# A change to a kernel

A Trainium2 kernel in Tile. Each change is traced through the code before it is run; then its result is given, and at the end why.

## The inputs

From the reference program:

~~~python
kernel_name = 'mk_conv_preact_d4_conv_nchw128_c5f77c'
~~~

The reference program's inputs, by name, type and shape:

~~~text
x: float32 [8, 128, 56, 56]
L0_conv_W_qkv: float32 [128, 384]
L0_conv_b_qkv: float32 [384]
L0_conv_lepe_w: float32 [128, 1, 3, 3]
L0_conv_lepe_b: float32 [128]
L0_conv_W_o: float32 [128, 128]
L0_conv_b_o: float32 [128]
L1_conv_gamma: float32 [128]
L1_conv_beta: float32 [128]
L1_conv_w_in: float32 [256, 128]
L1_conv_b_in: float32 [256]
L1_conv_w_ih: float32 [512, 256]
L1_conv_b_ih: float32 [512]
L1_conv_w_hh: float32 [512, 512]
L1_conv_b_hh: float32 [512]
L1_conv_w_out: float32 [128, 512]
L1_conv_b_out: float32 [128]
L2_conv_w3: float32 [128, 128, 3, 3]
L2_conv_w1: float32 [128, 128]
L2_conv_b: float32 [128, 128]
L3_conv_w1: float32 [128, 128, 3, 3]
L3_conv_w2: float32 [128, 128, 3, 3]
L3_conv_gamma1: float32 [128]
L3_conv_beta1: float32 [128]
L3_conv_mean1: float32 [128]
L3_conv_var1: float32 [128]
L3_conv_gamma2: float32 [128]
L3_conv_beta2: float32 [128]
L3_conv_mean2: float32 [128]
L3_conv_var2: float32 [128]
~~~

## The kernel

This version passes the check below. Parts that the changes do not touch are left out, as marked.

~~~python
import itertools
from contextlib import ExitStack
import numpy as np
import concourse.bass as bass
import concourse.tile as tile
from concourse import mybir
from concourse._compat import with_exitstack
F32 = mybir.dt.float32
I32 = mybir.dt.int32
U32 = mybir.dt.uint32
AF = mybir.ActivationFunctionType
ALU = mybir.AluOpType
AX = mybir.AxisListType
PSUM = bass.MemoryType.PSUM
P = 128
B = 8
HW = 56
NPX = HW * HW
NW = 7
WS = 8
NWIN = NW * NW
WPX = WS * WS
BLK = NW * WPX
NBLK = NPX // BLK
# ... lines 25 to 27 left out
KI, KH = RIN // P, RH // P
PW = HW + 2
EPS = 1e-5
NCH = 17
TC = 186
LEAD = NCH * TC - NPX
WARM = 56
CL = P // 4
VECTORS = (("gamma", 1), ("beta", 1), ("b_in", KI), ("b_ih", KH), ("b_hh", KH), ("b_out", 1))
SEAM = 4e-6
@with_exitstack
def conv_stack_kernel(ctx: ExitStack, tc: tile.TileContext, a: dict, out: bass.AP):
    nc = tc.nc
    const = ctx.enter_context(tc.tile_pool(name="const", bufs=1))
    xpool = ctx.enter_context(tc.tile_pool(name="x", bufs=1))
    small = ctx.enter_context(tc.tile_pool(name="small", bufs=2))
    dram = ctx.enter_context(tc.tile_pool(name="dram", bufs=1, space=bass.MemoryType.DRAM))
    X = xpool.tile([P, B, NPX], F32, name="X")
    xkeep = dram.tile([B, P, NPX], F32, name="xkeep")
    def load_const(name, shape, pool=None):
# ... lines 48 to 50 left out
    def load_x(b, lo, hi, engine):
        cols = slice(lo * BLK, hi * BLK)
        engine.dma_start(X[:, b, cols], a["x"][b][:, cols])
    for lo, hi in ((0, 2), (2, 4), (4, 6), (6, 7)):
# ... lines 55 to 58 left out
    root = const.tile([P, 1], F32, name="root")
# ... lines 60 to 62 left out
    def inv_std(var, n, name):
        sd = small.tile([P, n], F32, name=f"sd_{name}", tag=f"sd{n}")
        nc.scalar.activation(sd, var, AF.Sqrt, bias=eps)
# ... lines 66 to 68 left out
    def channel_stats(b, mv, name):
        st = small.tile([P, NBLK, 6], F32, name=f"st_{name}", tag="st")
        for i in range(NBLK):
            nc.vector.bn_stats(st[:, i, :], X[:, b, i * BLK : (i + 1) * BLK])
        nc.vector.bn_aggr(mv, st.rearrange("p i s -> p (i s)"))
    def group_stats(mean, var, n, psum, tag, name):
        pm = psum.tile([P, n], F32, name=f"pm_{name}", tag=tag)
        nc.tensor.matmul(pm, gavg, mean, start=True, stop=True)
        gm = small.tile([P, n], F32, name=f"gm_{name}", tag=f"gm{n}")
# ... lines 78 to 86 left out
    def group_norm(b, psum, tag, name, mv=None):
        if mv is None:
            mv = small.tile([P, 2], F32, name=f"mv_{name}", tag="mv")
            channel_stats(b, mv, name)
        gm, _, pv = group_stats(mv[:, 0:1], mv[:, 1:2], 1, psum, tag, name)
        _, r = inv_std(pv, 1, name)
        return gm, r
    keep = ctx.enter_context(tc.tile_pool(name="keep", bufs=1))
    broken = keep.tile([1, 1], I32, name="broken")
    held = keep.tile([P, KH * (NCH - 1) * B // 16], F32, name="held")
    between = ExitStack()
    samp = between.enter_context(tc.tile_pool(name="samp", bufs=2))
    with ExitStack() as l0:
# ... lines 100 to 119 left out
        for lo, hi in ((0, 4), (4, 7)):
# ... lines 121 to 140 left out
        qs, ks, selrs, v3s, lepes, os_, st1, norms = {}, {}, {}, {}, {}, {}, {}, {}
        later, tails = [], []
        def fill(pe, end=None, scalar=False):
# ... lines 144 to 154 left out
        def measure(b):
            st = norms[b] = {}
            mv = small.tile([P, 2], F32, name=f"mv0_{b}", tag="mv0", bufs=3)
            stt = small.tile([P, NBLK, 6], F32, name=f"st0_{b}", tag="st0", bufs=3)
            def stats(i):
                nc.vector.bn_stats(stt[:, i, :], X[:, b, i * BLK : (i + 1) * BLK])
                if i == NBLK - 1:
                    nc.vector.bn_aggr(mv, stt.rearrange("p i s -> p (i s)"))
            def mean_mm():
                st["pm"] = psum([P, 1], f"pm0_{b}")
                nc.tensor.matmul(st["pm"], gavg, mv[:, 0:1], start=True, stop=True)
            def mean_end():
                st["gm"] = small.tile([P, 1], F32, name=f"gm0_{b}", tag="gm0", bufs=4)
                nc.vector.tensor_copy(st["gm"], st["pm"])
                d = small.tile([P, 1], F32, name=f"d0_{b}", tag="d0")
                nc.vector.tensor_sub(d, mv[:, 0:1], st["gm"])
                st["e"] = small.tile([P, 1], F32, name=f"e0_{b}", tag="e0")
                nc.vector.tensor_mul(st["e"], d, d)
                nc.vector.tensor_add(st["e"], st["e"], mv[:, 1:2])
            def var_mm():
                st["pv"] = psum([P, 1], f"pv0_{b}")
                nc.tensor.matmul(st["pv"], gavg, st["e"], start=True, stop=True)
            def first_root():
                sd = small.tile([P, 1], F32, name="sd0", tag="sd1")
# ... lines 179 to 181 left out
                st["off"] = small.tile([P, 1], F32, name="off", tag="off", bufs=1)
                nc.vector.tensor_scalar(st["off"], st["gm"], st["r"], -1.0, ALU.mult, ALU.mult)
# ... lines 184 to 197 left out
        def preparation(b):
            st = norms.pop(b)
            xm = samp.tile([P, NWIN], F32, name=f"xm_{b}", tag="xm", bufs=1)
            first = samp.tile([P, NWIN, WPX], F32, name="vp_first", tag="kT") if b == 0 else None
# ... lines 202 to 209 left out
                    nc.vector.tensor_scalar(dst, src, st["gm"], st["r"], ALU.subtract, ALU.mult)
            def sums(i):
                wins = slice(i * NW, (i + 1) * NW)
                nc.vector.tensor_reduce(xm[:, wins], xw[:, wins, :], AX.X, ALU.add)
            def normal(i):
                normalise(i)
                sums(i)
# ... lines 217 to 266 left out
                    nc.tensor.matmul(st["pw"][:, s], wqkv[:, s * P : (s + 1) * P], xm, start=True, stop=True)
# ... lines 268 to 271 left out
                    nc.vector.tensor_scalar(t, st["pw"][:, s], mul, bias, ALU.mult, ALU.add)
# ... lines 273 to 297 left out
        def queries(b, i):
# ... lines 299 to 302 left out
            def end():
# ... lines 304 to 309 left out
        def neighbours(b, i):
            t = strip.tile([3 * CL, 4, (WS + 2) * PW], F32, name=f"v3_{b}_{i}", tag="v3", bufs=1)
            flat = vimg[b % 2].rearrange("(g c) u v -> c g (u v)", c=CL)
# ... lines 313 to 318 left out
        def depthwise(b, i):
            st = {}
            def mm():
                rows = v3s.pop((b, i)).rearrange("p g (u v) -> p g u v", v=PW)
# ... lines 323 to 329 left out
            def end():
# ... lines 331 to 340 left out
        def project(b, i):
            st, cols = {}, slice(i * BLK, (i + 1) * BLK)
            def mm():
                st["py"] = ps_p.tile([P, BLK], F32, name=f"py_{b}_{i}", tag="pp")
# ... lines 345 to 347 left out
            def end():
                nc.vector.scalar_tensor_tensor(X[:, b, cols], st["py"], bo, X[:, b, cols], ALU.add, ALU.add)
                later.append(lambda: nc.gpsimd.dma_start(xkeep[b][:, cols], X[:, b, cols]))
                tails.append(stats)
            def stats():
                if i == 0:
                    st1[b] = small.tile([P, NBLK, 6], F32, name=f"st1_{b}", tag="st1")
                nc.vector.bn_stats(st1[b][:, i, :], X[:, b, cols])
                if i == NW - 1:
                    nc.vector.bn_aggr(mv1[:, b, :], st1[b].rearrange("p i s -> p (i s)"))
# ... lines 358 to 474 left out
        END, FIRST = B * NWIN // 2, -2
        LIGHT, ONE, LONG = range(3)
        MANY = 11
# ... lines 478 to 482 left out
        def job(ready, due, get, scalar=False, size=ONE, name=None, behind=()):
# ... lines 484 to 488 left out
        ET = mybir.EngineType
        order = l0.enter_context(ExitStack())
        order.enter_context(tc.manual_schedule(engines={ET.PE, ET.Activation, ET.DVE, ET.Pool}))
# ... lines 492 to 499 left out
        stats, mean, var = made[measure, 0] = measure(0)
# ... lines 501 to 507 left out
        _, keys, image, pixels, means, route, normalise, sums = made[preparation, 0] = preparation(0)
# ... lines 509 to 527 left out
        def second():
# ... lines 529 to 544 left out
        for b in range(1, B):
            at = [FIRST + 1] * NBLK if b == 1 else [pair_of(b - 2, 0) + i for i in range(NBLK)]
# ... lines 547 to 554 left out
            at = [pair_of(b - 1, i * NW) - 6 for i in range(NBLK)]
            if b == 1:
                at = [max(t, 2 + 2 * i) for i, t in enumerate(at)]
# ... lines 558 to 569 left out
        for p in range(FIRST, END + 6):
# ... lines 571 to 573 left out
            one = next((t for t in ready if not t[4]), None)
            if long:
                one, two = one if len(ready) > MANY else None, long
            else:
                two = next((t for t in ready if t is not one), None)
# ... lines 579 to 630 left out
        for p in range(FIRST, END + 6):
            now, then = 0 <= p < END, 0 <= p + 1 < END
            one, two, light = (t and t[3]() for t in plan[p])
# ... lines 634 to 664 left out
        for _ in range(n):
            nc.tensor.matmul(t, gavg, gavg, start=True, stop=True)
    with ExitStack() as l1:
        c1 = l1.enter_context(tc.tile_pool(name="c1", bufs=1))
        pre = ExitStack()
        ps_1 = pre.enter_context(tc.tile_pool(name="ps_1", bufs=1, space=PSUM))
        whh, wih, win_t, wout = weights
        at = np.cumsum([0] + [n for _, n in VECTORS])
        gamma, beta, bin_, bih, bhh, bout = (vecs[:, lo:hi] for lo, hi in zip(at, at[1:]))
        borders = pre.enter_context(ExitStack())
        borders.enter_context(tc.manual_schedule(engines={mybir.EngineType.PE}))
# ... lines 676 to 684 left out
        gm, d, pv = group_stats(mean, var, B, ps_1, "pa", "l1")
        warm(14, ps_1, "pa")
        sd, r = inv_std(pv, B, "l1")
# ... lines 688 to 700 left out
        vb = c1.tile([P, 1], F32, name="vb1")
# ... lines 702 to 710 left out
        row = fast.enter_context(tc.tile_pool(name="row", bufs=2))
        ps_r = fast.enter_context(tc.tile_pool(name="ps_r", bufs=2, space=PSUM))
        ps_a = fast.enter_context(tc.tile_pool(name="ps_a", bufs=2, space=PSUM))
        def pieces(t):
            c = 0 if t >= LEAD else 1
            at = c * TC + t - LEAD
# ... lines 717 to 723 left out
        def stats(j):
            nc.vector.bn_stats(st2[:, j, :], tiles[j])
# ... lines 726 to 731 left out
        def prepare(s):
            xn = row.tile([P, 2, NCH, B], F32, name=f"xn_{s}", tag="xn")
            engine = nc.gpsimd if s else nc.vector
            for t in range(2):
                c, src = pieces(pixel(s) + t)
                if c:
                    nc.gpsimd.memset(xn[:, t, :c], 0.0)
                nc.gpsimd.tensor_tensor(
                    xn[:, t, c:], src,
                    ctr.rearrange("p (o b) -> p o b", o=1).broadcast_to((P, NCH - c, B)), ALU.subtract,
                )
                engine.tensor_tensor(
                    xn[:, t, c:], xn[:, t, c:],
                    scl.rearrange("p (o b) -> p o b", o=1).broadcast_to((P, NCH - c, B)), ALU.mult,
                )
            inp = row.tile([P, KI, 2, NCH, B], F32, name=f"inp_{s}", tag="inp")
            for m in range(KI):
                pi = ps_a.tile([P, 2, NCH, B], F32, name=f"pi_{s}_{m}", tag="pi")
                nc.tensor.matmul(pi, win_t[:, m * P : (m + 1) * P], xn, start=True, stop=True)
                th = row.tile([P, 2, NCH, B], F32, name=f"th_{s}_{m}", tag="th")
                nc.scalar.activation(th, pi, AF.Tanh, bias=bine[:, m : m + 1])
                nc.vector.scalar_tensor_tensor(
                    inp[:, m], pi, bine[:, m : m + 1], th, ALU.add, ALU.subtract,
                )
            return inp
# ... lines 757 to 760 left out
        def step(s, x, prev, hs, between=None):
            ps = [ps_r.tile([P, 2, NCH, B], F32, name=f"ps_{s}_{f}", tag=f"ps{f}") for f in range(2)]
            fresh = known(s) is None
# ... lines 764 to 777 left out
            if s < WARM:
                g = row.tile([P, KH, NCH, B], F32, name=f"gk_{s}", tag="gk", bufs=4)
                for m in range(KH):
                    nc.vector.tensor_scalar(g[:, m], ps[m // 2][:, m % 2], bg[:, m : m + 1], None, ALU.add)
# ... lines 782 to 785 left out
            for f in range(2):
                if prev:
                    mm(f, (2, 3), True)
                if fresh:
                    for i in range(2):
                        m = 2 * f + i
                        nc.scalar.activation(hs[f][:, s % 2, i], ps[f][:, i], AF.Tanh, bias=bg[:, m : m + 1])
                else:
                    v = row.tile([P, 2, NCH, B], F32, name=f"v_{s}_{f}", tag=f"v{f}")
                    nc.vector.tensor_tensor(v, ps[f], x[:, 2 * f : 2 * f + 2], ALU.add)
                    nc.scalar.activation(hs[f][:, s % 2], v, AF.Tanh)
        def outputs(s, hs):
            po = ps_a.tile([P, 2, NCH, B], F32, name=f"po_{s}", tag="po")
            def part(ks):
                for k in ks:
                    nc.tensor.matmul(po, wout[:, k, :], hs[k // 2][:, :, k % 2], start=(k == 0), stop=(k == KH - 1))
            def end():
                part((2, 3))
                for t in range(2):
                    c, dst = pieces(pixel(s) + t)
                    nc.vector.scalar_tensor_tensor(dst, po[:, t, c:], bout, dst, ALU.add, ALU.add)
            return [lambda: part((0, 1)), end]
        with tc.manual_schedule(engines={mybir.EngineType.PE}):
            END = WARM + TC
            x, prev, todo = prepare(0), None, []
            done = cuts[1:-1]
            for s in range(0, END, 2):
                hs = [row.tile([P, 2, 2, NCH, B], F32, name=f"hs{f}_{s}", tag=f"hs{f}", bufs=3) for f in range(2)]
                for t in range(2):
                    if known(s) is not None:
                        x = recall(s + t)
                    if todo:
                        todo.pop(0)()
                    step(s + t, x, hs if t else prev, hs)
                    if t == 0 and s + 2 < END and known(s + 2) is None:
                        nxt = prepare(s + 2)
# ... lines 822 to 824 left out
                if done and s >= WARM and pixel(s) > done[0] + 1:
                    stats(len(cuts) - 2 - len(done))
                    if len(done) == 1:
                        stats(len(cuts) - 2)
                    done.pop(0)
                x, prev = nxt, hs
                if s >= WARM:
                    todo = outputs(s, hs)
                if s + 2 == WARM:
                    first = [row.tile([P, 2, 2, NCH, B], F32, name=f"first{f}", tag=f"hs{f}", bufs=3) for f in range(2)]
                    for f in range(2):
                        nc.vector.tensor_copy(first[f][:, 1, :, 1:, :], hs[f][:, 1, :, : NCH - 1, :])
                        nc.gpsimd.memset(first[f][:, 1, :, 0, :], 0.0)
                        nc.gpsimd.tensor_copy(seam[:, 2 * f : 2 * f + 2], hs[f][:, 1, :, : NCH - 1, :])
                    prev = first
# ... lines 840 to 842 left out
            for j in range(len(tiles) - 2, len(tiles)):
                stats(j)
# ... lines 845 to 851 left out
        while part.shape[1] > held.shape[1]:
            half = part.shape[1] // 2
            out_ = part[:, :half] if half > held.shape[1] else held
            nc.gpsimd.tensor_tensor(out_, part[:, :half], part[:, half:], ALU.mult)
            part = out_
        nc.scalar.activation(root, prev[1][:, 1, 1, 0, 0:1], AF.Sqrt, bias=eps, scale=0.0)
        fast.close()
    between.close()
    def convolutions(held=None):
        with ExitStack() as l2:
            c2 = l2.enter_context(tc.tile_pool(name="c2", bufs=1))
            few = l2.enter_context(tc.tile_pool(name="few", bufs=2))
            ps_g = l2.enter_context(tc.tile_pool(name="ps_g", bufs=2, space=PSUM))
            def padded(pool, name, shape):
                p = pool.tile(shape, F32, name=name, tag=name)
                if len(shape) == 3:
                    nc.gpsimd.memset(p[:, 0:PW:PW - 1, :], 0.0)
                    nc.gpsimd.memset(p[:, :, 0:PW:PW - 1], 0.0)
                else:
                    nc.gpsimd.memset(p[:, :, 0:PW:PW - 1, :], 0.0)
                return p
            pad3 = padded(c2, "pad3", [P, PW, PW])
            p2 = ExitStack()
            pool2 = p2.enter_context(tc.tile_pool(name="pool2", bufs=1))
            ps_c = p2.enter_context(tc.tile_pool(name="ps_c", bufs=4, space=PSUM))
            pads = [pad3, padded(pool2, "pad2", [P, PW, PW])]
            g3 = pool2.tile([3 * CL, 4, PW * PW], F32, name="g3")
# ... lines 879 to 883 left out
            nc.sync.dma_start(m1, a["m1"])
            bmat = pool2.tile([P, P], F32, name="bmat")
            nc.sync.dma_start(bmat, a["L2_conv_b"])
            bsum = few.tile([P, 1], F32, name="bsum")
            bnv = few.tile([P, 2, 4], F32, name="bnv")
            for k in range(2):
                for v, n in enumerate(("gamma", "beta", "mean", "var")):
                    nc.sync.dma_start(
                        bnv[:, k, v : v + 1], a[f"L3_conv_{n}{k + 1}"].rearrange("(p o) -> p o", o=1)
                    )
            bns = few.tile([P, 2, 2], F32, name="bns")
            bn = [(bns[:, k, 0:1], bns[:, k, 1:2]) for k in range(2)]
            rows3 = g3.rearrange("p r (u v) -> p r u v", v=PW)
            CH = (0, 10, 18, 34, 50, PW)
            class Norm:
                def __init__(self, b, name, st=None):
                    self.b, self.name = b, name
                    self.mv = few.tile([P, 2], F32, name=f"mv_{name}", tag="mv2", bufs=3)
                    self.st = few.tile([P, NBLK, 6], F32, name=f"st_{name}", tag="st2") if st is None else st
                    self.known = st is not None
                def stats(self, i):
                    if not self.known:
                        nc.vector.bn_stats(self.st[:, i, :], X[:, self.b, i * BLK : (i + 1) * BLK])
                    if i == NBLK - 1:
                        nc.vector.bn_aggr(self.mv, self.st.rearrange("p i s -> p (i s)"))
                def mean_mm(self):
                    self.pm = ps_g.tile([P, 1], F32, name=f"pm_{self.name}", tag="pg")
                    nc.tensor.matmul(self.pm, gavg, self.mv[:, 0:1], start=True, stop=True)
                def mean_end(self):
                    self.gm = few.tile([P, 1], F32, name=f"gm_{self.name}", tag="gm2")
                    nc.vector.tensor_copy(self.gm, self.pm)
                    self.e = few.tile([P, 1], F32, name=f"e_{self.name}", tag="e2")
                    nc.vector.tensor_sub(self.e, self.mv[:, 0:1], self.gm)
                    nc.vector.tensor_mul(self.e, self.e, self.e)
                    nc.vector.tensor_add(self.e, self.e, self.mv[:, 1:2])
                def var_mm(self):
                    self.pv = ps_g.tile([P, 1], F32, name=f"pv_{self.name}", tag="pg")
                    nc.tensor.matmul(self.pv, gavg, self.e, start=True, stop=True)
# ... lines 922 to 931 stand in the diff
                        X[:, self.b, (lo - 1) * HW : (hi - 1) * HW].rearrange("p (u v) -> p u v", v=HW),
                        self.gm, self.r, ALU.subtract, ALU.mult,
                    )
            def spread(b, c):
                flat = pads[b % 2].rearrange("p u v -> p (u v)")
                lo, hi = CH[c] * PW, CH[c + 1] * PW
                for r in range(4):
                    for k in range(3):
                        n = hi - lo - k
                        dst = g3[k * CL : (k + 1) * CL, r, lo : lo + n]
                        src = flat[r * CL : (r + 1) * CL, lo + k : lo + k + n]
                        if r == k:
                            nc.scalar.copy(dst, src)
                        else:
                            (nc.sync, nc.gpsimd)[(r + k) % 2].dma_start(dst, src)
            pcs = {}
            def within(n):
                i = n % NBLK
                pcs[n] = ps_c.tile([P, WS, HW], F32, name=f"pc2_{n}", tag="pc")
                for dy in range(3):
                    for r in range(4):
                        nc.tensor.matmul(
                            pcs[n][r * CL : (r + 1) * CL], w3[:, dy, r, :],
                            rows3[:, r, i * WS + dy : i * WS + dy + WS, :HW], start=(dy == 0), stop=False,
                        )
            def between(n):
                b, i = divmod(n, NBLK)
                nc.tensor.matmul(
                    pcs[n], w1, pads[b % 2][:, 1 + i * WS : 1 + (i + 1) * WS, 1 : 1 + HW], start=False, stop=True
                )
            def add(n):
                b, i = divmod(n, NBLK)
                cols = slice(i * BLK, (i + 1) * BLK)
                nc.vector.scalar_tensor_tensor(
                    X[:, b, cols], pcs.pop(n).rearrange("p u v -> p (u v)"), bsum, X[:, b, cols], ALU.add, ALU.add
                )
# ... lines 968 to 983 stand in the diff
                    ga, be, me, va = (bnv[:, k, v : v + 1] for v in range(4))
                    sd = few.tile([P, 1], F32, name=f"sdb{k}", tag="sdb")
                    nc.scalar.activation(sd, va, AF.Sqrt, bias=eps)
                    nc.vector.reciprocal(sc, sd)
                    nc.vector.tensor_mul(sc, sc, ga)
                    nc.vector.tensor_mul(sh, me, sc)
                    nc.vector.tensor_sub(sh, be, sh)
            def judge():
                ones = few.tile([P, 1], F32, name="ones")
                worst = few.tile([P, 1], F32, name="worst")
                def gather():
                    nc.vector.memset(ones, 1.0)
                    nc.vector.tensor_reduce(worst, held, AX.X, ALU.min)
                def count():
                    pn = ps_g.tile([1, 1], F32, name="pn", tag="pg")
                    nc.tensor.matmul(pn, worst, ones, start=True, stop=True)
                    nc.vector.tensor_scalar(broken, pn, P - 0.5, None, ALU.is_lt)
                return gather, count
            ET = mybir.EngineType
            weights, verdict = [], None
            norms = [Norm(0, "l2_0", known if held is not None else None), Norm(1, "l2_1")]
            with ExitStack() as order:
                if held is not None:
                    order.enter_context(tc.manual_schedule(engines={ET.PE, ET.Activation, ET.DVE, ET.Pool}))
                for i in range(NBLK):
                    norms[0].stats(i)
                warm(8, ps_g, "pg")
                norms[0].mean_mm()
                norms[0].mean_end()
                norms[0].var_mm()
                warm(26, ps_g, "pg")
                norms[1].stats(0)
                norms[0].root()
                for c in range(5):
                    norms[0].normal([c])
                    spread(0, c)
                nc.vector.tensor_mul(w1, w1, m1)
                nc.vector.tensor_reduce(bsum, bmat, AX.X, ALU.add)
                for i in range(1, NBLK):
                    norms[1].stats(i)
                for n in range(B * NBLK):
                    b, i = divmod(n, NBLK)
                    if i == 0 and b + 2 <= B:
                        norms.append(Norm((b + 2) % B, f"l2_{b + 2}"))
                    then = norms[b + 1]
                    within(n)
                    if i == 1:
                        then.mean_mm()
                        then.mean_end()
                    if i == 2:
                        then.var_mm()
                        then.root()
                    if n % 2:
                        between(n - 1)
                        between(n)
                        add(n - 1)
                        add(n)
                    if i == 3:
                        then.normal([0, 1])
                        then.normal([2])
                        then.normal([3, 4])
                    if b + 1 < B:
                        for c in {3: (0, 1), 4: (2,), 6: (3, 4)}.get(i, ()):
                            spread(b + 1, c)
                    if b + 2 <= B:
                        norms[b + 2].stats(i)
                    if held is not None and b == 1 and i in (3, 5):
                        verdict = verdict or judge()
                        verdict[i == 5]()
                    if (b, i) == (1, 4):
                        batch_norms()
                    if i == 0 and b in (1, 3):
                        weights.append(transformed(f"w{(b + 1) // 2}c_t"))
                    if 1 <= b <= 4 and i >= 3:
                        for f in weights[-1][1][i - 3 + 4 * ((b - 1) % 2) :][:1]:
                            f()
            (ua, _), (ub, _) = weights
# ... lines 1061 to 1145 stand in the diff
    with tc.If(flag > 0):
        for b in range(B):
            nc.sync.dma_start(X[:, b, :], xkeep[b])
        with ExitStack() as l1:
            c1 = l1.enter_context(tc.tile_pool(name="c1b", bufs=1))
            sequential_rnn(tc, a, X, c1, *rnn_weights(nc, c1, a), bine, bg, bout, ctr, scl)
        convolutions()
def rnn_weights(nc, pool, a):
    win_t = pool.tile([P, RIN], F32, name="win_t")
    nc.sync.dma_start(win_t, a["w_in_t"])
    wih = pool.tile([P, KI, RH], F32, name="wih")
    nc.sync.dma_start(wih, a["w_ih_t"].rearrange("(k p) h -> p k h", p=P))
    whh = pool.tile([P, KH, RH], F32, name="whh")
    nc.sync.dma_start(whh, a["w_hh_t"].rearrange("(k p) h -> p k h", p=P))
    wout = pool.tile([P, KH, P], F32, name="wout")
    nc.sync.dma_start(wout, a["w_out_t"].rearrange("(k p) o -> p k o", p=P))
    return win_t, wih, whh, wout
def sequential_rnn(tc, a, X, c1, win_t, wih, whh, wout, bine, bg, bout, ctr, scl):
    nc = tc.nc
    with ExitStack() as st:
        seq = st.enter_context(tc.tile_pool(name="seq", bufs=1))
        row = st.enter_context(tc.tile_pool(name="seqrow", bufs=2))
        ps_r = st.enter_context(tc.tile_pool(name="sps_r", bufs=1, space=PSUM))
        ps_h = st.enter_context(tc.tile_pool(name="sps_h", bufs=1, space=PSUM))
        ps_a = st.enter_context(tc.tile_pool(name="sps_a", bufs=2, space=PSUM))
        _sequential_rnn(tc, a, X, seq, row, ps_r, ps_h, ps_a, win_t, wih, whh, wout, bine, bg, bout, ctr, scl)
def _sequential_rnn(tc, a, X, c1, row, ps_r, ps_h, ps_a, win_t, wih, whh, wout, bine, bg, bout, ctr, scl):
    nc = tc.nc
    xg = [c1.tile([P, HW, KH, B], F32, name=f"xg{i}", tag=f"xg{i}") for i in range(2)]
    hs = [
        [c1.tile([P, HW, 2, 32], F32, name=f"hs{i}{f}", tag=f"hs{i}{f}") for f in range(2)]
        for i in range(2)
    ]
    for h in hs[0] + hs[1]:
        nc.gpsimd.memset(h, 0.0)
    hsum = c1.tile([P, B], F32, name="hsum")
    nc.sync.dma_start(hsum, a["hsum"])
    RB = HW * B
    uid = itertools.count()
    def gate_inputs(off, dst):
        u = next(uid)
        state = {}
        def norm():
            xn = row.tile([P, HW, B], F32, name=f"xn_{u}", tag="xn")
            view = xn.rearrange("p t b -> p b t")
            nc.gpsimd.tensor_tensor(
                view, X[:, :, bass.ds(off, HW)],
                ctr.rearrange("p (b o) -> p b o", o=1).broadcast_to((P, B, HW)), ALU.subtract,
            )
            nc.gpsimd.tensor_tensor(
                xn, xn, scl.rearrange("p (o b) -> p o b", o=1).broadcast_to((P, HW, B)), ALU.mult
            )
            state["xn"] = xn.rearrange("p t b -> p (t b)")
            state["inp"] = row.tile([P, KI, RB], F32, name=f"inp_{u}", tag="inp")
        def shrink(m):
            pi = ps_a.tile([P, RB], F32, name=f"pi_{u}_{m}", tag="pa")
            nc.tensor.matmul(pi, win_t[:, m * P : (m + 1) * P], state["xn"], start=True, stop=True)
            th = row.tile([P, RB], F32, name=f"th_{u}_{m}", tag="th")
            nc.scalar.activation(th, pi, AF.Tanh, bias=bine[:, m : m + 1])
            nc.vector.scalar_tensor_tensor(
                state["inp"][:, m, :], pi, bine[:, m : m + 1], th, ALU.add, ALU.subtract
            )
        def gate_mm(m, k):
            if k == 0:
                state[m] = ps_a.tile([P, HW, B], F32, name=f"pg_{u}_{m}", tag="pa")
# ... lines 1211 to 1215 left out
            if k == KI - 1:
                nc.scalar.activation(dst[:, :, m, :], state[m], AF.Identity, bias=bg[:, m : m + 1])
        steps = [norm] + [lambda m=m: shrink(m) for m in range(KI)]
        steps += [lambda m=m, k=k: gate_mm(m, k) for m in range(KH) for k in range(KI)]
        return steps
    def outputs(off, h):
        u = next(uid)
        state = {}
        def mm(k):
            if k == 0:
                state["po"] = ps_a.tile([P, HW, B], F32, name=f"po_{u}", tag="pa")
            nc.tensor.matmul(state["po"], wout[:, k, :], h[k // 2][:, :, k % 2, :B], start=(k == 0), stop=(k == KH - 1))
            if k == KH - 1:
                xr = X[:, :, bass.ds(off, HW)]
                nc.vector.scalar_tensor_tensor(
                    xr, state["po"].rearrange("p t b -> p b t"), bout, xr, ALU.add, ALU.add
                )
        return [lambda k=k: mm(k) for k in range(KH)]
    def recur(i, between):
        u = next(uid)
        todo = list(between)
        every = HW / max(1, len(todo))
        for t in range(HW):
            src, at = (hs[i], t - 1) if t else (hs[1 - i], HW - 1)
            pa = [ps_r.tile([P, RH // 2], F32, name=f"pa_{u}_{t}_{f}", tag=f"pa{f}") for f in range(2)]
            for f in range(2):
                for k in range(KH):
                    nc.tensor.matmul(
                        pa[f][32 * k : 32 * k + 32, :], src[k // 2][:, at, k % 2, :],
# ... lines 1245 to 1255 left out
            while todo and (len(between) - len(todo)) * every <= t:
                todo.pop(0)()
        for step in todo:
            step()
    def row_pair(off, last):
        recur(0, gate_inputs(off + HW, xg[1]))
        recur(1, outputs(off, hs[0]) + ([] if last else gate_inputs(off + 2 * HW, xg[0])))
        for step in outputs(off + HW, hs[1]):
# ... lines 1264 to 1266 left out
    npair = HW // 2
    with tc.For_i(0, npair - 1, 1) as i:
        row_pair(i * (2 * HW), False)
    row_pair((npair - 1) * 2 * HW, True)
ORDER = np.arange(P).reshape(CL, 4).T.reshape(P)
def _layouts(inputs):
    g = {k: np.asarray(v) for k, v in inputs.items()}
    ch = np.arange(P)
    one = np.float32
# ... lines 1276 to 1278 left out
    lepe = np.zeros((3, CL, 3, 4, CL), one)
# ... lines 1280 to 1282 left out
    a = {
# ... lines 1284 to 1293 left out
        "ident": np.eye(P, dtype=one),
        "gavg": (ORDER[:, None] // 4 == ORDER[None, :] // 4).astype(one) / one(4),
        "hmask": (ch[:, None] // 16 % 2 == np.arange(2)[None, :]).astype(one),
        "own": (ch[:, None] // 64 == ch[None, :] // 16 % 2).astype(one),
        "hsum": (ch[:, None] % 32 == np.arange(B)[None, :]).astype(one),
        "m1": (~same).astype(one),
# ... lines 1300 to 1314 left out
def kernel(**inputs):
# ... lines 1316 to 1319 left out
    for name, v in _layouts(inputs).items():
        arrays[f"in_{name}_dram"] = v
        aps[name] = nc.dram_tensor(f"in_{name}_dram", v.shape, mybir.dt.from_np(v.dtype), kind="ExternalInput").ap()
# ... lines 1323 to 1328 left out
~~~

## The check

Each version is built for the chip and then run in the instruction-level simulator with its race detector on. The run must end, and the outputs must be finite and agree with the reference within bounds. A version can fail by a data race, a semaphore race, a deadlock, NaN or inf, wrong values, a read of memory that it has not written, or a refusal by the build. The simulator fills memory that was never written with NaN and refuses most reads of bytes that still belong to an earlier tile. Tile gives a tile its slot at its first write; tiles of one tag take their slots in the order in which the code first writes them, while other ready work may be reordered; a deadlock over slots is found when the kernel is built.

## Change 1, to the kernel above

~~~diff
--- before.py
+++ after.py
@@ -922,10 +922,12 @@
                 def root(self):
                     self.sd = few.tile([P, 1], F32, name=f"sd_{self.name}", tag="sd2")
                     nc.scalar.activation(self.sd, self.pv, AF.Sqrt, bias=eps)
+                def invert(self):
+                    self.r = few.tile([P, 1], F32, name=f"r_{self.name}", tag="r2")
+                    nc.vector.reciprocal(self.r, self.sd)
                 def normal(self, cs):
                     if cs[0] == 0:
-                        self.r = few.tile([P, 1], F32, name=f"r_{self.name}", tag="r2")
-                        nc.vector.reciprocal(self.r, self.sd)
+                        self.invert()
                     lo, hi = max(CH[cs[0]], 1), min(CH[cs[-1] + 1], PW - 1)
                     nc.vector.tensor_scalar(
                         pads[self.b % 2][:, lo:hi, 1 : 1 + HW],
@@ -968,16 +970,23 @@
             def transformed(name):
                 w = pool2.tile([P, 9, P], F32, name=f"t_{name}", tag="t")
                 nc.sync.dma_start(w, a[name])
-                u = c2.tile([P, 3, 4, P], F32, name=f"u_{name}", tag=f"u_{name}")
-                g = w.rearrange("p (y x) o -> p y x o", x=3)
-                one, two = u[:, :, 1, :], u[:, :, 2, :]
+                u = c2.tile([P, 3, 6, P], F32, name=f"u_{name}", tag=f"u_{name}")
+                g = w.rearrange("p (y x) o -> p x y o", x=3)
+                at = u.rearrange("p y k o -> p k y o")
+                dve = nc.vector
+                def first():
+                    dve.tensor_scalar(at[:, 0], g[:, 0], 0.25, None, ALU.mult)
+                    dve.tensor_copy(at[:, 5], g[:, 2])
                 return u, [
-                    lambda: nc.vector.tensor_copy(u[:, :, 0, :], g[:, :, 0, :]),
-                    lambda: nc.vector.tensor_copy(u[:, :, 3, :], g[:, :, 2, :]),
-                    lambda: nc.vector.tensor_add(two, g[:, :, 0, :], g[:, :, 2, :]),
-                    lambda: nc.vector.tensor_add(one, two, g[:, :, 1, :]),
-                    lambda: nc.vector.tensor_sub(two, two, g[:, :, 1, :]),
-                    lambda: nc.vector.tensor_scalar(u[:, :, 1:3, :], u[:, :, 1:3, :], 0.5, None, ALU.mult),
+                    first,
+                    lambda: dve.tensor_add(at[:, 2], g[:, 0], g[:, 2]),
+                    lambda: dve.tensor_add(at[:, 1], at[:, 2], g[:, 1]),
+                    lambda: dve.tensor_sub(at[:, 2], at[:, 2], g[:, 1]),
+                    lambda: dve.scalar_tensor_tensor(at[:, 4], g[:, 2], 4.0, g[:, 0], ALU.mult, ALU.add),
+                    lambda: dve.scalar_tensor_tensor(at[:, 3], g[:, 1], 2.0, at[:, 4], ALU.mult, ALU.add),
+                    lambda: dve.scalar_tensor_tensor(at[:, 4], g[:, 1], -2.0, at[:, 4], ALU.mult, ALU.add),
+                    lambda: (dve.tensor_scalar(at[:, 1:3], at[:, 1:3], -1.0 / 6, None, ALU.mult),
+                             dve.tensor_scalar(at[:, 3:5], at[:, 3:5], 1.0 / 24, None, ALU.mult)),
                 ]
             def batch_norms():
                 for k, (sc, sh) in enumerate(bn):
@@ -1061,85 +1070,146 @@
             p2.close()
             c3 = l2.enter_context(tc.tile_pool(name="c3", bufs=1))
             blk = l2.enter_context(tc.tile_pool(name="blk", bufs=2))
-            ps_w = l2.enter_context(tc.tile_pool(name="ps_w", bufs=3, space=PSUM))
-            H2 = HW // 2
-            va = padded(c3, "va", [P, 4, PW, H2])
-            vb = padded(c3, "vb", [P, 4, PW, H2])
+            ps_w = l2.enter_context(tc.tile_pool(name="ps_w", bufs=2, space=PSUM))
+            RB, H4 = 14, HW // 4
+            NB = HW // RB
+            CUT = (1, 2 + RB, 2 + 2 * RB, 2 + 3 * RB, PW - 1)
+            va = padded(c3, "va", [P, 6, PW, H4])
+            vb = padded(c3, "vb", [P, 6, PW, H4])
             edges = []
             for i in range(2):
-                e = c3.tile([P, WS, PW], F32, name=f"edge{i}", tag=f"edge{i}")
+                e = c3.tile([P, RB, PW], F32, name=f"edge{i}", tag=f"edge{i}")
                 nc.gpsimd.memset(e[:, :, 0:PW:PW - 1], 0.0)
                 edges.append(e)
-            def column_sums(v, rows, img):
-                d = [img[:, :, k : k + 2 * H2 - 1 : 2] for k in range(4)]
-                nc.gpsimd.tensor_tensor(v[:, 0, rows, :], d[0], d[2], ALU.subtract)
-                nc.vector.tensor_tensor(v[:, 1, rows, :], d[1], d[2], ALU.add)
-                nc.vector.tensor_tensor(v[:, 2, rows, :], d[2], d[1], ALU.subtract)
-                nc.gpsimd.tensor_tensor(v[:, 3, rows, :], d[1], d[3], ALU.subtract)
-            def conv3(u, v, i, name):
-                pc = ps_w.tile([P, 4, 256], F32, name=name, tag="pw")
-                m = [pc[:, k, : WS * H2].rearrange("p (y x) -> p y x", x=H2) for k in range(4)]
-                for k in (1, 2, 0, 3):
+            def column_sums(v, lo, img, name, quick=False):
+                n = img.shape[1]
+                rows = slice(lo, lo + n)
+                low, high = (img[:, :, k : k + HW].rearrange("p r (t k) -> p k r t", k=4) for k in (0, 2))
+                ab, ce, fg = (
+                    blk.tile([P, 2, RB + 1, H4], F32, name=f"{k}_{name}", tag=k, bufs=1 + (k == "ce"))[:, :, :n]
+                    for k in ("ab", "ce", "fg")
+                )
+                other = nc.vector if quick else nc.gpsimd
+                def differences():
+                    nc.vector.scalar_tensor_tensor(ab, low[:, 1:3], -4.0, high[:, 1:3], ALU.mult, ALU.add)
+                    other.tensor_tensor(ce, high[:, 1:3], low[:, 1:3], ALU.subtract)
+                    nc.gpsimd.tensor_tensor(fg, low[:, 0:4:3], high[:, 0:4:3], ALU.subtract)
+                    other.tensor_tensor(v[:, 1, rows], ab[:, 1], ab[:, 0], ALU.add)
+                    other.tensor_tensor(v[:, 2, rows], ab[:, 1], ab[:, 0], ALU.subtract)
+                def ends():
+                    for k, m in ((3, 2.0), (4, -2.0)):
+                        nc.vector.scalar_tensor_tensor(v[:, k, rows], ce[:, 0], m, ce[:, 1], ALU.mult, ALU.add)
+                    nc.vector.scalar_tensor_tensor(v[:, 0, rows], fg[:, 0], 4.0, ce[:, 1], ALU.mult, ALU.add)
+                    nc.vector.scalar_tensor_tensor(v[:, 5, rows], ce[:, 0], -4.0, fg[:, 1], ALU.mult, ALU.subtract)
+                return differences, ends
+            def products(u, v, i, name):
+                pc = ps_w.tile([P, 3, 2, 256], F32, name=name, tag="pw")
+                for k, (bank, half) in ((1, (0, 0)), (3, (0, 1)), (2, (1, 0)), (4, (1, 1)), (0, (2, 0)), (5, (2, 1))):
                     for dy in range(3):
                         nc.tensor.matmul(
-                            m[k], u[:, dy, k, :], v[:, k, i * WS + dy : i * WS + dy + WS, :],
-                            start=(dy == 0), stop=(dy == 2),
+                            pc[:, bank, half, : RB * H4].rearrange("p (y x) -> p y x", x=H4), u[:, dy, k, :],
+                            v[:, k, i * RB + dy : i * RB + dy + RB, :], start=(dy == 0), stop=(dy == 2),
                         )
-                c = blk.tile([P, WS, H2], F32, name=f"c_{name}", tag="c")
-                nc.scalar.copy(c, m[1])
-                t = blk.tile([P, 2, WS, H2], F32, name=f"t_{name}", tag="t")
-                nc.vector.tensor_tensor(t[:, 0], c, m[2], ALU.add)
-                nc.vector.tensor_tensor(t[:, 1], c, m[2], ALU.subtract)
-                y = blk.tile([P, WS, H2, 2], F32, name=f"y_{name}", tag="yy")
-                nc.vector.tensor_tensor(y[:, :, :, 0], t[:, 0], m[0], ALU.add)
-                nc.vector.tensor_tensor(y[:, :, :, 1], t[:, 1], m[3], ALU.subtract)
+                return pc
+            def outputs(pc, name):
+                shape = [P, 2, RB * H4]
+                m = [pc[:, k, :, : RB * H4] for k in range(3)]
+                c, c2_, s, d, w = (blk.tile(shape, F32, name=f"{k}_{name}", tag=k) for k in ("c", "cc", "s", "d", "w"))
+                nc.scalar.copy(c, m[0])
+                nc.scalar.copy(c2_, m[1])
+                nc.vector.tensor_tensor(s, c, m[1], ALU.add)
+                nc.gpsimd.tensor_tensor(d, c, c2_, ALU.subtract)
+                nc.gpsimd.tensor_tensor(w[:, 0], s[:, 0], s[:, 1], ALU.add)
+                y = blk.tile([P, RB, H4, 4], F32, name=f"y_{name}", tag="y", bufs=3)
+                at = y.rearrange("p y x o -> p o (y x)")
+                nc.vector.scalar_tensor_tensor(at[:, 2], s[:, 1], 4.0, s[:, 0], ALU.mult, ALU.add)
+                nc.vector.scalar_tensor_tensor(at[:, 1], d[:, 1], 2.0, d[:, 0], ALU.mult, ALU.add)
+                nc.vector.scalar_tensor_tensor(w[:, 1], d[:, 1], 8.0, d[:, 0], ALU.mult, ALU.add)
+                nc.vector.tensor_tensor(at[:, 0:4:3], w, m[2], ALU.add)
                 return y.rearrange("p y x o -> p y (x o)")
-            def shift(b, gm, r):
-                sh = small.tile([P, 1], F32, name=f"sh_{b}", tag="sh")
-                nc.vector.tensor_mul(sh, gm, r)
-                nc.vector.tensor_sub(sh, bn[1][1], sh)
-                return dict(r=r, sh=sh)
-            def prepare(b):
-                end = {}
-                mv = small.tile([P, 2], F32, name=f"mv3_{b}", tag="mv")
-                def norm():
-                    gm, r = group_norm(b, ps_g, "pg", f"l3_{b}", mv)
-                    nc.vector.tensor_scalar(
-                        pad3[:, 1 : 1 + HW, 1 : 1 + HW], X[:, b, :].rearrange("p (u v) -> p u v", v=HW),
-                        gm, r, ALU.subtract, ALU.mult,
-                    )
-                    end.update(shift(b, gm, r))
-                half = HW // 2
-                sums = lambda y: column_sums(va, slice(1 + y, 1 + y + half), pad3[:, 1 + y : 1 + y + half, :])
-                stats = lambda: channel_stats(b, mv, f"l3_{b}")
-                return end, [stats, norm, lambda: sums(0), lambda: sums(half)]
-            def layer3(b, end):
-                then, steps = prepare(b + 1) if b + 1 < B else (None, [])
-                for i in range(NBLK):
-                    y = conv3(ua, va, i, f"pc3a_{b}_{i}")
-                    mid = edges[(b * NBLK + i) % len(edges)]
+            def shift(norm):
+                off = few.tile([P, 1], F32, name=f"off_{norm.name}", tag="off")
+                nc.vector.tensor_scalar(off, norm.gm, norm.r, -1.0, ALU.mult, ALU.mult)
+                sh = few.tile([P, 1], F32, name=f"sh_{norm.name}", tag="sh")
+                nc.vector.tensor_add(sh, bn[1][1], off)
+                norm.off, norm.sh = off, sh
+            def normal(norm, k):
+                lo, hi = CUT[k], CUT[k + 1]
+                nc.scalar.activation(
+                    pad3[:, lo:hi, 1 : 1 + HW],
+                    X[:, norm.b, (lo - 1) * HW : (hi - 1) * HW].rearrange("p (u v) -> p u v", v=HW),
+                    AF.Identity, bias=norm.off, scale=norm.r,
+                )
+            waiting = []
+            def settle():
+                for f in waiting:
+                    f()
+                waiting.clear()
+            def into_va(name, k, quick=False):
+                return column_sums(va, CUT[k], pad3[:, CUT[k] : CUT[k + 1], :], f"{name}_{k}", quick)
+            def layer3(b, norm, begin):
+                then = Norm(b + 1, f"l3_{b + 1}") if b + 1 < B else None
+                for i in range(NB):
+                    name = f"pc3a_{b}_{i}"
+                    pc = products(ua, va, i, name)
+                    if then and i == 2:
+                        then.mean_mm()
+                    if then and i == 3:
+                        then.var_mm()
+                    for f in begin.get(i, ()):
+                        f()
+                    y = outputs(pc, name)
+                    mid = edges[i % 2]
                     nc.scalar.activation(mid[:, :, 1 : 1 + HW], y, AF.Relu, bias=bn[0][1], scale=bn[0][0])
-                    column_sums(vb, slice(1 + i * WS, 1 + (i + 1) * WS), mid)
-                    if i == NBLK - 2 and steps:
-                        steps.pop(0)()
-                for i in range(NBLK):
-                    cols = slice(i * BLK, (i + 1) * BLK)
-                    y = conv3(ub, vb, i, f"pc3b_{b}_{i}")
-                    u = blk.tile([P, WS, HW], F32, name=f"u_{b}_{i}", tag="u")
-                    nc.scalar.activation(u, y, AF.Identity, bias=end["sh"], scale=bn[1][0])
-                    u = u.rearrange("p u v -> p (u v)")
-                    nc.vector.scalar_tensor_tensor(u, X[:, b, cols], end["r"], u, ALU.mult, ALU.add)
-                    y = blk.tile([P, BLK], F32, name=f"y_{b}_{i}", tag="y")
-                    nc.vector.scalar_tensor_tensor(y, u, 0.0, X[:, b, cols], ALU.max, ALU.add)
-                    nc.sync.dma_start(out[b][:, cols], y)
-                    if steps:
-                        steps.pop(0)()
+                    settle()
+                    first, second = column_sums(vb, 1 + i * RB, mid, name)
+                    if then and i == 0:
+                        for k in range(4):
+                            then.stats(k)
+                    first()
+                    waiting.append(second)
+                    if then and i == 1:
+                        for k in range(4, NBLK):
+                            then.stats(k)
+                    if then and i == 2:
+                        then.mean_end()
+                    if then and i == 3:
+                        then.root()
+                        then.invert()
+                        shift(then)
+                        normal(then, 0)
+                        normal(then, 1)
+                for i in range(NB):
+                    name = f"pc3b_{b}_{i}"
+                    pc = products(ub, vb, i, name)
+                    y = outputs(pc, name)
+                    nc.scalar.activation(y, y, AF.Identity, bias=norm.sh, scale=bn[1][0])
+                    settle()
+                    if then:
+                        first, second = into_va(f"va_{b}", i)
+                        first()
+                        waiting.append(second)
+                        if i < 2:
+                            normal(then, i + 2)
+                    flat, cols = y.rearrange("p u v -> p (u v)"), slice(i * RB * HW, (i + 1) * RB * HW)
+                    def residual(flat=flat, cols=cols):
+                        nc.vector.scalar_tensor_tensor(flat, X[:, b, cols], norm.r, flat, ALU.mult, ALU.add)
+                        nc.vector.scalar_tensor_tensor(flat, flat, 0.0, X[:, b, cols], ALU.max, ALU.add)
+                        nc.sync.dma_start(out[b][:, cols], flat)
+                    waiting.insert(0, residual)
                 return then
-            for lo, hi in ((1, 11), (11, 27), (27, 43), (43, 57)):
-                column_sums(va, slice(lo, hi), pad3[:, lo:hi, :])
-            end = shift(0, norms[B].gm, norms[B].r)
-            for b in range(B):
-                end = layer3(b, end)
+            with ExitStack() as order:
+                if held is not None:
+                    order.enter_context(tc.manual_schedule(engines={ET.PE, ET.Activation, ET.DVE, ET.Pool}))
+                norm = norms[B]
+                parts = [into_va("begin", k, True) for k in range(2)]
+                for f in itertools.chain(*parts):
+                    f()
+                shift(norm)
+                begin = {k - 2: [lambda k=k: [f() for f in into_va("begin", k)]] for k in (2, 3)}
+                for b in range(B):
+                    norm = layer3(b, norm, {} if b else begin)
+                settle()
     convolutions(held)
     flag = nc.values_load(broken[0:1, 0:1], min_val=0, max_val=1,
                           skip_runtime_bounds_check_because="the result of a comparison")
~~~

### Trace

**1. Hunks, in order.**
- `Norm.invert`: the reciprocal into `self.r` (tag `r2`) moves into its own method, still called by `normal` when `cs[0] == 0`.
- `transformed`: `u` goes from `[P,3,4,P]` to `[P,3,6,P]`, with eight closures instead of six.
- PSUM: `ps_w` goes from `bufs=3` to 2. `pc` is `[P,3,2,256]`.
- `va`, `vb` become `[P,6,PW,14]`. `edges` become 14 rows.
- `column_sums` uses `blk` tags `ab` (1 slot), `ce` (2), `fg` (1), and returns two closures.
- `products`/`outputs` replace `conv3`, with tags `c cc s d w` (2 slots each) and `y` (3).
- `shift`, `normal`, `waiting`, `settle`, `into_va`, `layer3` are new or rewritten, run under `manual_schedule` of PE, Activation, DVE and Pool when `held` is given.

**2. Weight closures: do all eight run?** The index is `i - 3 + 4 * ((b - 1) % 2)` for i = 3..6. At b=1 it gives 0..3 and at b=2 it gives 4..7; b=3 and b=4 repeat this for the second set. Eight closures, eight calls. With g0, g1, g2 the planes are g0/4, -(g0+g1+g2)/6, -(g0-g1+g2)/6, (g0+2g1+4g2)/24, (g0-2g1+4g2)/24 and g2. In plane 4, `at[:, 4]` is read for plane 3 before being overwritten. This is the usual six-point filter transform.

**3. Input transform.** `low[:, j]` is d_j and `high[:, j]` is d_{j+2}; the largest column is 2+55 = 57, inside PW = 58.
- ab = (d3-4d1, d4-4d2), so v1 and v2 are their sum and difference.
- ce = (d3-d1, d4-d2), so v3, v4 = ±2·ce0+ce1.
- fg = (d0-d2, d3-d5), because `0:4:3` takes 0 and 3.
- v0 = 4d0-5d2+d4 and v5 = -4(d3-d1)-(d3-d5) = 4d1-5d3+d5.

All match the needed transform. CUT = (1,16,30,44,57) gives 15, 14, 14 and 13 rows, within the RB+1 = 15 allocated.

**4. Output transform and banks.** Each `pc` is 3·2·1024 = 6144 bytes, or three banks. Two slots make six, and `ps_g` takes two, for a total of eight. Bank 0 holds m1, m3; bank 1 holds m2, m4; bank 2 holds m0, m5. Each group of three matmuls ends before the next `start=True` in its bank, and the Trainium skill's PSUM page says that flag clears bits, not data. s and d are the sums and differences; y2 = s0+4s1, y1 = d0+2d1, y0 = s0+s1+m0, y3 = d0+8d1+m5. These are right. Each VectorE instruction has at most one PSUM input: `s` takes `c` from SBUF, and the last add takes `w` from SBUF. Pool reads only SBUF.

**5. Operand dimensions.** `scalar_tensor_tensor(ab, low[:, 1:3], -4.0, high[:, 1:3], ...)` has free steps 1 (k), 58 (r) and 4 (t). Fourteen t steps of 4 reach 56, not 58, so nothing merges and three free dimensions remain. The DVE operand page says that three 3-D patterns leave no immediate in the `tensor_tensor` layout. Whether this instruction's layout holds three free dimensions beside -4.0 is not settled by it. This remains an open doubt, not a finding.

**6. Row coverage of `va`.** Product i reads rows 14i to 14i+15. i=0 needs rows up to 15 (part 0), i=1 up to 29 (part 1), i=2 up to 43 (part 2) and i=3 up to 57, where row 57 is the zero border. `begin = {0: part 2, 1: part 3}`, so each part is written before its product. For later b, `normal(then, 0)` and `normal(then, 1)` precede the `into_va` calls, and `normal(then, i + 2)` fills parts 2 and 3 in time.

**7. One slot for `fg`: is the old tile always finished before the next is first written?** `differences` writes `fg` on Pool, and `ends` reads it on DVE. `ends` may be parked in `waiting`.
- Start: `itertools.chain(*parts)` runs part 0 differences, ends, then part 1 differences, ends. Each `fg` is read before the next write. Closed there.
- b=0, i=0: `begin[0]` runs part 2 complete, with `waiting` empty. `settle()` does nothing. Then `first()` for `pc3a_0_0` writes `fg` into the only slot, and `waiting.append(second)` parks its reads.
- b=0, i=1: `products` is issued, then `for f in begin.get(i, ())` runs **before** `outputs` and before `settle()`. It executes `into_va("begin", 3)`, both closures.

**8. Following that trip on the queues.** Pool order: `nc.gpsimd.tensor_tensor(fg, ...)` for `begin_3` needs the slot held by `fg_pc3a_0_0`. That slot is free only after both DVE reads in the parked `second` (v0 and v5).

DVE order: `begin_3` issues ab, then `ends`: v3, v4, then `scalar_tensor_tensor(v[:, 0, rows], fg[:, 0], ...)`, which reads the new `fg`. Only afterwards come the `outputs` work and `settle()`, with the reads of the old `fg`.

So Pool's new `fg` waits for DVE's later old-`fg` reads, while those stand behind DVE's v0 of `begin_3`, which waits for Pool's new `fg`. The cycle is closed.

**9. Can anything break the cycle?** The first call is `convolutions(held)`, so `manual_schedule` covers both DVE and Pool, and the written order stands. VectorE is also strict FIFO. `bufs=1 + (k == "ce")` gives two slots to `ce` only, so `ce` survives this trip, but `fg` has one. `ab` is consumed inside `differences`, so it is free. The `begin_3` sum cannot be hoisted or swapped with `settle`. Nothing opens it.

**10. Remaining places.** In later trips, and in the second loop, `settle()` precedes `first()`, so `fg` is clean. `y` has three slots: `residual` is parked for one trip and settled after the next `outputs`, needing two. Only b=0, i=1 offends. In the fallback call, `held` is None and the scheduler may reorder, but the main call already fails. Total SBUF cannot be formed, since pools are left out.

**11. Weighing.** The arithmetic, banks and row coverage hold. The slot cycle on `fg` at b=0, i=1 is certain under the fixed order and should be found while the build allocates slots. The three-dimensional operand with an immediate is the lesser possibility of a build refusal. The forecast is a deadlock.

Verdict before the run: it deadlocks (chance of passing: 4 in 100).

### Result

The version was refused by the build.

~~~text
AssertionError: scalar_tensor_tensor: in0 lowers to [[3364, 128], [1, 2], [58, 15], [4, 14]], which has 3 free dimensions of more than one element; the compiler back end takes at most two besides the partition dimension (contiguous dimensions merge: slice or rearrange the operand so that they do, or issue one scalar_tensor_tensor per outer index) (the compiler back end: "ScalarTensorTensor instruction requires 2D or 3D inputs")
  line 1395, in kernel: conv_stack_kernel(tc, aps, y)
  line 1213, in conv_stack_kernel: convolutions(held)
  line 1207, in convolutions: f()
  line 1094, in differences: nc.vector.scalar_tensor_tensor(ab, low[:, 1:3], -4.0, high[:, 1:3], ALU.mult, ALU.add)
~~~

## Why change 1 failed

Another version passed the same check. Against the failing version:

~~~diff
--- before.py
+++ after.py
@@ -1091,7 +1091,10 @@
                 )
                 other = nc.vector if quick else nc.gpsimd
                 def differences():
-                    nc.vector.scalar_tensor_tensor(ab, low[:, 1:3], -4.0, high[:, 1:3], ALU.mult, ALU.add)
+                    for k in range(2):
+                        nc.vector.scalar_tensor_tensor(
+                            ab[:, k], low[:, 1 + k], -4.0, high[:, 1 + k], ALU.mult, ALU.add
+                        )
                     other.tensor_tensor(ce, high[:, 1:3], low[:, 1:3], ALU.subtract)
                     nc.gpsimd.tensor_tensor(fg, low[:, 0:4:3], high[:, 0:4:3], ALU.subtract)
                     other.tensor_tensor(v[:, 1, rows], ab[:, 1], ab[:, 0], ALU.add)
@@ -1114,7 +1117,10 @@
             def outputs(pc, name):
                 shape = [P, 2, RB * H4]
                 m = [pc[:, k, :, : RB * H4] for k in range(3)]
-                c, c2_, s, d, w = (blk.tile(shape, F32, name=f"{k}_{name}", tag=k) for k in ("c", "cc", "s", "d", "w"))
+                c, c2_, s, d, w = (
+                    blk.tile(shape, F32, name=f"{k}_{name}", tag=k, bufs=2 - (k == "cc"))
+                    for k in ("c", "cc", "s", "d", "w")
+                )
                 nc.scalar.copy(c, m[0])
                 nc.scalar.copy(c2_, m[1])
                 nc.vector.tensor_tensor(s, c, m[1], ALU.add)
@@ -1156,8 +1162,9 @@
                         then.mean_mm()
                     if then and i == 3:
                         then.var_mm()
-                    for f in begin.get(i, ()):
-                        f()
+                    if i in begin:
+                        settle()
+                        begin[i]()
                     y = outputs(pc, name)
                     mid = edges[i % 2]
                     nc.scalar.activation(mid[:, :, 1 : 1 + HW], y, AF.Relu, bias=bn[0][1], scale=bn[0][0])
@@ -1202,11 +1209,11 @@
                 if held is not None:
                     order.enter_context(tc.manual_schedule(engines={ET.PE, ET.Activation, ET.DVE, ET.Pool}))
                 norm = norms[B]
-                parts = [into_va("begin", k, True) for k in range(2)]
-                for f in itertools.chain(*parts):
-                    f()
+                for k in range(2):
+                    for f in into_va("begin", k, True):
+                        f()
                 shift(norm)
-                begin = {k - 2: [lambda k=k: [f() for f in into_va("begin", k)]] for k in (2, 3)}
+                begin = {k - 2: lambda k=k: [f() for f in into_va("begin", k)] for k in (2, 3)}
                 for b in range(B):
                     norm = layer3(b, norm, {} if b else begin)
                 settle()
~~~

The build refuses `nc.vector.scalar_tensor_tensor(ab, low[:, 1:3], -4.0, high[:, 1:3], ALU.mult, ALU.add)`. The message states the deciding rule: besides the partition dimension, this instruction takes at most two free dimensions of more than one element, after contiguous ones merge.

`low` is a view of a `pad3` slice, rearranged by `"p r (t k) -> p k r t"`. Its free steps are 1 for k, 58 for r (PW = 58) and 4 for t. The slice `low[:, 1:3]` keeps two k values, and the first part has `CUT[1] - CUT[0]` = 16 - 1 = 15 rows with H4 = 14. That gives `[1, 2], [58, 15], [4, 14]`. None merge: 14 steps of 4 reach 56, not 58, and 15 rows of 58 do not match the step of 1. The refusal comes at the first `f()` on `into_va("begin", 0, True)`, while the kernel is still being written out.

The repair loops `for k in range(2)` and passes `low[:, 1 + k]` and `high[:, 1 + k]`, leaving `[58, 15], [4, 14]`. Each plane `ab[:, k]` gets the same arithmetic as before, so this cures the fault. The other `scalar_tensor_tensor` calls of `column_sums` read single planes such as `ce[:, 0]`, whose rows are contiguous and merge.

On a chip. The build refuses this version, so no program exists and nothing reaches a chip.

The trace in hindsight. Step 5 stopped at the fault. It counted three unmerged free dimensions correctly, then called the matter "an open doubt, not a finding". It leaned on the Trainium skill's remark about `s3s3d3_tt`, which says that layout has no immediate and does not settle `scalar_tensor_tensor`. The legality of a three-dimensional operand was never decided. The kernel and the diff printed the steps and counts needed, and knowing the limit of two would have closed it.

Step 11 then ranked the slot cycle above this. Even with both present, the refusal is met first: the operand is rejected when `differences` is first called, before slots are allocated.

The cycle on `fg` in steps 7 to 9 follows from the printed order: `begin[1]` would be issued while the `second` of `pc3a_0_0` was still in `waiting`. It is likely real, but not run here. The passing version does not have it, because `settle()` now precedes `begin[i]()`, so the old `fg` is read before the new one is written.

To carry over. When a change gives `scalar_tensor_tensor` a sliced or rearranged operand, write out its steps and counts, merge contiguous dimensions, and check that at most two free dimensions remain. Rank such a refusal ahead of any slot deadlock.
